# A change to a kernel

A Trainium2 kernel in raw Bass. Each change is traced through the code before it is run; then its result is given, and at the end why.

## The inputs

The reference program's inputs, by name, type and shape:

~~~text
L0_attn_x: float32 [16, 512, 128]
L0_attn_Wq: float32 [128, 128]
L0_attn_bq: float32 [128]
L0_attn_Wk: float32 [128, 128]
L0_attn_bk: float32 [128]
L0_attn_Wv: float32 [128, 128]
L0_attn_bv: float32 [128]
L0_attn_Wo: float32 [128, 128]
L0_attn_bo: float32 [128]
L0_ffn_alpha: float32 []
L0_ffn_w_gate: float32 [128, 8]
L0_ffn_b_gate: float32 [8]
L0_ffn_W1m: float32 [128, 512]
L0_ffn_b1m: float32 [512]
L0_ffn_W2m: float32 [512, 128]
L0_ffn_b2m: float32 [128]
L0_ffn_W1e: float32 [8, 128, 512]
L0_ffn_b1e: float32 [8, 512]
L0_ffn_W2e: float32 [8, 512, 128]
L0_ffn_b2e: float32 [8, 128]
L0_c: float32 [16, 128]
L0_wmod: float32 [128, 768]
L1_attn_W_qkv: float32 [16, 128, 24]
L1_attn_W_out: float32 [16, 8, 128]
L1_ffn_wqkv: float32 [2, 128, 1536]
L1_ffn_q_scale: float32 [2, 64]
L1_ffn_k_scale: float32 [2, 64]
L1_ffn_wo: float32 [2, 512, 128]
L1_ffn_ln_g: float32 [2, 128]
L1_ffn_ln_b: float32 [2, 128]
L1_ffn_w1: float32 [2, 128, 682]
L1_ffn_b1: float32 [2, 682]
L1_ffn_w2: float32 [2, 341, 128]
L1_ffn_b2: float32 [2, 128]
L1_c: float32 [16, 128]
L1_wmod: float32 [128, 768]
L2_attn_Wq: float32 [128, 128]
L2_attn_Wk: float32 [128, 128]
L2_attn_Wv: float32 [128, 128]
L2_attn_Wo: float32 [128, 128]
L2_ffn_wg: float32 [128, 128]
L2_ffn_we: float32 [128, 128, 128]
L2_c: float32 [16, 128]
L2_wmod: float32 [128, 768]
L3_attn_wq: float32 [128, 128]
L3_attn_bq: float32 [128]
L3_attn_wk: float32 [128, 128]
L3_attn_bk: float32 [128]
L3_attn_wv: float32 [128, 128]
L3_attn_bv: float32 [128]
L3_attn_wo: float32 [128, 128]
L3_attn_bo: float32 [128]
L3_ffn_Wfc_s: float32 [128, 512]
L3_ffn_bfc_s: float32 [512]
L3_ffn_Wproj_s: float32 [512, 128]
L3_ffn_bproj_s: float32 [128]
L3_ffn_Wr: float32 [128, 8]
L3_ffn_Wfc: float32 [8, 128, 512]
L3_ffn_bfc: float32 [8, 512]
L3_ffn_Wproj: float32 [8, 512, 128]
L3_ffn_bproj: float32 [8, 128]
L3_c: float32 [16, 128]
L3_wmod: float32 [128, 768]
~~~

## The kernel

This version passes the check below. Parts that the changes do not touch are left out, as marked.

~~~python
from contextlib import ExitStack
import concourse.bass as bass
import numpy as np
from concourse import mybir
F32 = mybir.dt.float32
BF16 = mybir.dt.bfloat16
U32 = mybir.dt.uint32
I32 = mybir.dt.int32
ALU = mybir.AluOpType
ACT = mybir.ActivationFunctionType
AX = mybir.AxisListType.X
P = 128
B = 16
S = 512
# ... lines 15 to 21 left out
    def wait(self, eng, step, k):
        value = step * self.per + (k + self.credit)
        if isinstance(value, int) and value <= self.credit:
            return
        eng.wait_ge(self.sem, value)
# ... lines 27 to 41 left out
def load_shared(net, ctx):
    nc, d = net.nc, net.d
    def sb(name, shape, dt=F32):
        return ctx.enter_context(nc.sbuf_tensor(name, shape, dt))
    net.passed = nc.alloc_semaphore("passed")
    net.X = sb("X", [P, B, S])
    net.MOD = sb("MOD", [P, 4, 6, B])
    net.ident = sb("ident", [P, P])
    net.center = sb("center", [P, P])
    net.mean = sb("mean", [P, P])
    net.ident_b = sb("ident_b", [P, P], BF16)
    net.H = sb("H", [P, B, S])
    net.eps = sb("eps", [P, 1])
    net.w3 = sb("w3", [P, B * 3])
    net.chosen = sb("chosen", [1, B * 2], U32)
    net.mask_qk = sb("mask_qk", [P, P], BF16)
    net.select = sb("select", [P, 4, P], BF16)
def modulation_phase(net):
    nc, d = net.nc, net.d
    with ExitStack() as ctx:
        def sb(name, shape, dt=F32):
            return ctx.enter_context(nc.sbuf_tensor(name, shape, dt))
# ... lines 64 to 70 left out
        loaded = nc.alloc_semaphore("mod_loaded")
# ... lines 72 to 78 left out
        def _(sp):
# ... lines 80 to 82 left out
            sp.dma_start(net.center[:], d["k_center"]).then_inc(loaded, 16)
            sp.dma_start(net.mean[:], d["k_mean"]).then_inc(loaded, 16)
# ... lines 85 to 91 left out
            for b in range(0, B, 4):
                sp.dma_start(net.X[:, b:b + 4], d["xT"][:, b:b + 4]).then_inc(x_loaded, 16)
# ... lines 94 to 132 left out
def at_least(eng, sem, value):
    if not (isinstance(value, int) and value <= 0):
        eng.wait_ge(sem, value)
def norm_phase(net, name, layer, part, small=None):
    nc, X, H = net.nc, net.X, net.H
    if small is not None:
        X, H = net.H, net.N
    shift, scale = net.MOD[:, layer, 3 * part], net.MOD[:, layer, 3 * part + 1]
    GROUPS = B // 4
    with ExitStack() as ctx:
        def sb(n, shape, dt=F32):
            return ctx.enter_context(nc.sbuf_tensor(name + n, shape, dt))
        sq = sb("sq", [P, 8, S])
        xs = sb("xs", [P, B, S])
        dev = sb("dev", [P, 2, S])
        ones = sb("ones", [P, P])
        warm = sb("warm", [P, 1])
# ... lines 150 to 152 left out
        rstd = ctx.enter_context(nc.psum_tensor(name + "rstd", [P, 4, S], F32))
        filled = nc.alloc_semaphore(name + "filled")
        centered = nc.alloc_semaphore(name + "centered")
        taken = nc.alloc_semaphore(name + "taken")
        variance = nc.alloc_semaphore(name + "variance")
        deviation = nc.alloc_semaphore(name + "deviation")
        inverse = nc.alloc_semaphore(name + "inverse")
        spread = nc.alloc_semaphore(name + "spread")
        scaled = nc.alloc_semaphore(name + "scaled")
# ... lines 162 to 164 left out
        def _(pe):
            def center(b):
                at_least(pe, taken, b - 2)
                if small is None:
                    mm = nc.tensor.matmul(xc[:, b % 3], net.center[:], X[:, b], start=True, stop=True)
                else:
                    nc.tensor.matmul(xc[:, b % 3], net.split_center[:, 0], X[:, b], start=True, stop=False)
                    mm = nc.tensor.matmul(xc[:, b % 3, 1:S], net.split_center[:, 1], X[:, b, 0:S - 1], start=False, stop=True)
                mm.then_inc(centered, 1)
            def average(q):
                pe.wait_ge(taken, 4 * q + 4)
                at_least(pe, deviation, q)
                for j in range(4):
                    mm = nc.tensor.matmul(var[32 * j:32 * j + 32], net.mean[:, 0:32], sq[:, (4 * q + j) % 8], start=True, stop=True,
                                          tile_position=(0, 32 * j))
                    mm.then_inc(variance, 1)
            def broadcast(q):
                pe.wait_ge(filled, 1)
                pe.wait_ge(inverse, q + 1)
                at_least(pe, scaled, 4 * q)
                for j in range(4):
                    mm = nc.tensor.matmul(rstd[:, j], ones[32 * j:32 * j + 1], dev[32 * j:32 * j + 1, q % 2], start=True, stop=True)
                    mm.then_inc(spread, 1)
# ... lines 188 to 196 left out
        def _(act):
            act.wait_ge(filled, 1)
            nc.scalar.activation(warm[:], ones[:, 0:1], ACT.Sqrt)
            def root(q):
                act.wait_ge(variance, 4 * q + 4)
                at_least(act, spread, 4 * (q - 1))
                nc.scalar.activation(dev[:, q % 2], var[:], ACT.Sqrt, bias=net.eps[:, 0:1]).then_inc(deviation, 1)
            for b in range(B):
                act.wait_ge(centered, b + 1)
                at_least(act, variance, 4 * (b // 4 - 1))
                nc.scalar.activation(sq[:, b % 8], xc[:, b % 3], ACT.Square)
                nc.scalar.activation(xs[:, b], xc[:, b % 3], ACT.Copy).then_inc(taken, 1)
# ... lines 209 to 212 left out
        def _(dve):
            nc.vector.memset(ones[:], 1.0).then_inc(filled, 1)
            def invert(q):
                dve.wait_ge(deviation, q + 1)
                nc.vector.reciprocal(dev[:, q % 2], dev[:, q % 2]).then_inc(inverse, 1)
            def scale_by(q):
                for j in range(4):
                    b = 4 * q + j
                    dve.wait_ge(spread, b + 1)
                    dve.wait_ge(taken, b + 1)
                    at_least(dve, shifted, b - 3)
                    g = scale[:, b:b + 1] if small is None else net.ln[:, 0, small:small + 1]
                    nc.vector.scalar_tensor_tensor(h0[:, b % 4], rstd[:, j], g, xs[:, b], ALU.mult, ALU.mult).then_inc(scaled, 1)
# ... lines 226 to 233 left out
        def _(pool):
            for b in range(B):
                pool.wait_ge(scaled, b + 1)
                s = shift[:, b:b + 1] if small is None else net.ln[:, 1, small:small + 1]
                nc.gpsimd.tensor_tensor(H[:, b], h0[:, b % 4], s.broadcast_to([P, S]), ALU.add).then_inc(shifted, 1)
# ... lines 239 to 295 left out
def heads16_phase(net, name, layer, causal, rope, w_sum):
    nc, X, H, d = net.nc, net.X, net.H, net.d
    gate = net.MOD[:, layer, 2]
    scale = float(1.0 / np.sqrt(np.float32(DH8)))
    with ExitStack() as ctx:
        def sb(n, shape, dt=F32):
            return ctx.enter_context(nc.sbuf_tensor(name + n, shape, dt))
        def sig(n, per):
            return Signal(ctx, nc, name + n, per)
        NQK = 4 if rope else 2
# ... lines 306 to 308 left out
        bv = sb("bv", [P, 1])
        turn = sb("turn", [P, 2, S]) if rope else None
        wo = sb("wo", [P, P])
        bo = sb("bo", [P, 1])
        gbo = sb("gbo", [P, B])
# ... lines 314 to 320 left out
        prob = sb("prob", [P, st.ring, 2, S])
# ... lines 322 to 328 left out
        comp = sb("comp", [P, H16 * S // P])
        heads = sb("heads", [P, S])
        rs = None if w_sum else sb("rs", [P, S])
        hcopy = sb("hcopy", [P, S])
# ... lines 333 to 338 stand in the diff
        def has(b):
            return not isinstance(b, int) or 0 <= b < B
        def a_exists(e, i):
            return has({"a": i, "O": i - 3, "Q": i + 2}[e[0]])
# ... lines 343 to 345 left out
        for k in range(st.n):
            if k == st.o and not w_sum:
# ... lines 348 to 353 left out
                b_order.append(("V", 0))
            b_order += [("b", k, 0), ("b", k, 1)]
        made_a = Ring(2, a_order, a_exists, lambda e: 2 if e[0] == "a" else 1)
        used_a = Ring(2, a_order, a_exists, lambda e: 1)
# ... lines 358 to 364 stand in the diff
        bias_sum = nc.alloc_semaphore(name + "bias_sum")
        g_ready = nc.alloc_semaphore(name + "g_ready")
        pa_made = nc.alloc_semaphore(name + "pa_made")
        pa_used = nc.alloc_semaphore(name + "pa_used")
        pb_made = nc.alloc_semaphore(name + "pb_made")
        pb_used = nc.alloc_semaphore(name + "pb_used")
        parts = sig("parts", 2)
# ... lines 372 to 379 left out
        heads_in = sig("heads_in", 16 * (8 if w_sum else 1))
# ... lines 381 to 389 left out
        LOADS = 7 if not w_sum else 3
# ... lines 391 to 403 left out
        def _(sp):
            sp.dma_start(wqk[:], d[name + "wqk"].rearrange("j p n -> p j n")).then_inc(loaded, 16)
            sp.dma_start(wv[:], d[name + "wv"]).then_inc(loaded, 16)
            if w_sum:
                sp.dma_start(wo[:], d[name + "wo"]).then_inc(loaded, 16)
            else:
                sp.dma_start(bqk[:], d[name + "bqk"]).then_inc(loaded, 16)
                sp.dma_start(turn[:], d[name + "turn"].rearrange("a p n -> p a n")).then_inc(loaded, 16)
                sp.dma_start(wo[:], d[name + "wo"].rearrange("g (j x) n -> (g j) x n", j=4)[:, 0:DH8]).then_inc(loaded, 16)
                sp.dma_start(bo[:], d[name + "bo"]).then_inc(loaded, 16)
                sp.dma_start(bv[:], d[name + "bv"].rearrange("(p o) -> p o", o=1)).then_inc(loaded, 16)
            sp.wait_ge(filled, 3)
            def stack(b, par, g):
                at_least(sp, pb_made, slot_made(b - 2, st.per_group * (g + 1) - 1))
                for e in range(2):
                    of = slice(8 * e + 2 * g, 8 * e + 2 * g + 2)
                    for side, to in enumerate((QS, KS)):
                        sp.dma_start(to[64 * e:64 * e + TERMS, par, 2 * g:2 * g + 2], spill[par, side, :, of]).then_inc(stacked[g].sem, 16)
            def step(i, par):
# ... lines 423 to 443 left out
                if has(i - 2):
# ... lines 445 to 450 left out
                    if w_sum:
# ... lines 452 to 454 left out
                    else:
                        if has(b - 1):
                            at_least(sp, pa_made, made_a.upto(i, ("O", 0)))
# ... lines 458 to 460 left out
                        sp.dma_start(inverses.rearrange("h (q n) -> (h q) n", q=8), comp[:]).then_inc(inv_out.sem, 16)
                        inv_out.wait(sp, b, 16)
                        sp.dma_start(rs[:], inverses.unsqueeze(1).broadcast_to([H16, DH8, S])).then_inc(inv_in.sem, 16)
                if has(i + 1):
# ... lines 465 to 474 stand in the diff
                                             qkp[:, side, part if side == 0 else r]).then_inc(spilled.sem, 16)
# ... lines 476 to 485 stand in the diff
                done = []
                for which, of, c0, c1, to in pieces:
                    for e in range(2):
                        rows = slice(64 * e, 64 * e + 64)
                        out = bank(e).rearrange("p (k c) -> p k c", c=P)[:, k0:diagonals[-1] // P + 1:by, to:to + c1 - c0]
                        piece = net.select[rows, of, c0:c1].unsqueeze(1).broadcast_to([64, len(diagonals), c1 - c0])
                        done.append(nc.tensor.matmul(out, net.select[rows, which], piece, start=False, stop=which == pieces[-1][0]))
                return done[-2:]
            def a_pair(b, i, par, k):
                bank = 2 * made_a.slot(par, ("a", k))
                at_least(pe, pa_used, used_a.before(i, ("a", k)))
# ... lines 497 to 509 left out
            def b_pair(b, i, par, k, s):
# ... lines 511 to 521 left out
                if causal:
                    done = mask(lambda e: PB[:, bank[e]], [c for pr, t, c in st.b[k]], [(0, 3, 64, 128, 0), (1, 3, 0, 128, 0)])
                for mm in done[-2:]:
                    mm.then_inc(pb_made, 1)
            def pv_pack(b, par, g, t, need, half):
# ... lines 527 to 529 left out
                at_least(pe, pb_used, ring_b.upto(b + later, ("b", at, 1)))
                if t == 0 and half != 1:
                    c_raw.wait(pe, b, g)
                for j in range(4):
                    pr, e = 2 * g + j // 2, j % 2
                    k, c = st.where[pr, t]
                    mm = nc.tensor.matmul(PO[32 * j:32 * j + 32, first:last], V[:, par, t, 8 * e + pr],
                                          prob[:, k % st.ring, e, c + first - q0:c + last - q0],
                                          start=(t == 0 and half != 1), stop=(t == (2 if causal else 3) and half != 0), tile_position=(0, 32 * j))
# ... lines 539 to 544 stand in the diff
                        at_least(pe, pb_used, ring_b.before(i, ("M", 0)))
                        m_split.wait(pe, i - 1, 1)
                        for t in range(NT):
                            mm = nc.tensor.matmul(PB[0:TERMS, k, t * P:(t + 1) * P], mp[:, t].rearrange("p r h -> p (r h)"), net.ident_b[:],
                                                  start=True, stop=True)
                        mm.then_inc(pb_made, 1)
                    if s == st.o and has(i - 3) and not w_sum:
                        at_least(pe, pa_used, used_a.before(i, ("O", 0)))
                        c_norm.wait(pe, i - 3, 1)
                        nc.tensor.matmul(PA[:, 2 * made_a.slot(par, ("O", 0))], wo[:], heads[:], start=True, stop=True).then_inc(pa_made, 1)
# ... lines 555 to 561 stand in the diff
                        h_here.wait(pe, i, 1)
                        for t in range(NT):
                            mm = nc.tensor.matmul(PB[:, k, t * P:(t + 1) * P], hcopy[:, t * P:(t + 1) * P], wv[:], start=True, stop=True)
                        mm.then_inc(pb_made, 1)
# ... lines 566 to 577 left out
        def _(act):
            def evacuate(b, par, g):
                pv_done.wait(act, b, 16 * (g + 1))
                raw_out.wait(act, b - 2, 64)
                nc.scalar.activation(cn[:, par, g], PO[:], ACT.Copy).then_inc(c_raw.sem, 1)
# ... lines 583 to 587 left out
            def step(i, par):
                for s in range(st.n):
                    if s == st.m and has(i - 1):
                        at_least(act, pb_made, ring_b.upto(i, ("M", 0)))
                        m_rows.wait(act, i - 2, 96)
                        nc.scalar.activation(mt[:], PB[0:TERMS, ring_b.slot(0, ("M", 0))], ACT.Copy).then_inc(pb_used, 1)
                    if s == st.v and has(i):
                        at_least(act, pb_made, ring_b.upto(i, ("V", 0)))
                        act.wait_ge(v_filled, 1)
                        pv_done.wait(act, i - 2, 64)
                        nc.scalar.activation(V[:, par, :, :, 0:DH8].rearrange("p t h dd -> p (t h) dd"),
                                             PB[:, ring_b.slot(0, ("V", 0))].rearrange("p (t h dd) -> p (t h) dd", t=NT, dd=DH8),
                                             ACT.Copy).then_inc(pb_used, 1)
                    b, k = (i - 2, s - st.lead + st.n) if s < st.lead else (i - 1, s - st.lead)
                    if has(b):
                        pv_done.wait(act, b, free_of(k))
                        for e in range(2):
                            at_least(act, pb_made, ring_b.upto(i, ("b", s, e)))
                            nc.scalar.activation(prob[:, k % st.ring, e], PB[:, ring_b.slot(0, ("b", s, e))], ACT.Exp,
                                                 scale=scale).then_inc(pb_used, 1)
                    for g in range(G):
                        later, at = st.place(st.evacuate[g])
                        if at == s and has(i - later):
                            evacuate(i - later, (par + later) % 2, g)
            steps(act, step)
        @block.gpsimd
# ... lines 614 to 619 stand in the diff
                    spilled.wait(pool, b - 1, 192)
                q, pt = qk[:, side], qkp[:, side]
                stand_alone(net, pool)
                if rope:
                    part_chain.link(pool, nc.gpsimd.tensor_tensor(q, q, t2[:, side], ALU.add))
# ... lines 625 to 629 left out
                nc.gpsimd.tensor_tensor(pt[:, 2], q, pt[:, 1], ALU.subtract).then_inc(parts.sem, 1)
            def step(i, par):
                if isinstance(i, int) and i == -1:
                    nc.gpsimd.memset(V[:], 1.0).then_inc(v_filled, 1)
# ... lines 634 to 639 stand in the diff
                    x = X[:, i - 2]
                    if isinstance(i, int) and i == 2:
                        pool.wait_ge(g_ready, 1)
                    nc.gpsimd.tensor_tensor(x, x, col(gbo, i - 2).broadcast_to([P, S]), ALU.add).then_inc(biased.sem, 1)
# ... lines 644 to 647 left out
                if has(i - 2):
                    heads_in.wait(pool, i - 2, heads_in.per)
                    if w_sum:
                        inverted.wait(pool, i - 2, 1)
                        out, by = heads[:].rearrange("p (dd l) -> p dd l", dd=DH8), comp[:].unsqueeze(1).broadcast_to([P, DH8, 64])
                    else:
                        inv_in.wait(pool, i - 2, 16)
                        out, by = heads[:], rs[:]
                    stand_alone(net, pool)
                    nc.gpsimd.tensor_tensor(out, out, by, ALU.mult).then_inc(c_norm.sem, 1)
# ... lines 658 to 670 stand in the diff
                side = n // 2 if rope else n
                parts.wait(dve, b - 1, side + 1)
                at_least(dve, pa_made, made_a.upto(i, ("Q", n)))
                of = PA[:, 2 * made_a.slot(par, ("Q", n))]
                if rope:
                    to = qk[:, side] if n % 2 == 0 else t2[:, side]
                    nc.vector.scalar_tensor_tensor(to, of, bqk[:, n:n + 1], turn[:, n % 2], ALU.add, ALU.mult).then_inc(pa_used, 1)
                else:
                    nc.vector.tensor_copy(qk[:, side], of).then_inc(pa_used, 1)
            def step(i, par):
                for s in range(st.n):
                    if s == st.o and not w_sum and has(i - 3):
                        x = X[:, i - 3]
                        at_least(dve, pa_made, made_a.upto(i, ("O", 0)))
                        biased.wait(dve, i - 3, 1)
                        nc.vector.scalar_tensor_tensor(x, PA[:, 2 * made_a.slot(par, ("O", 0))], col(gate, i - 3), x,
                                                       ALU.mult, ALU.add).then_inc(pa_used, 1)
# ... lines 688 to 693 stand in the diff
                        nc.vector.scalar_tensor_tensor(x, heads[:].rearrange("p (dd l) -> p l dd", dd=DH8), col(gbo, i - 3), x,
                                                       ALU.mult, ALU.add).then_inc(x_done.sem, 1)
                    if s == st.r and has(i - 2):
                        sums_in.wait(dve, i - 2, 16)
                        nc.vector.reciprocal(comp[:], comp[:]).then_inc(inverted.sem, 1)
                    if has(i):
                        bank = 2 * made_a.slot(par, ("a", s))
                        at_least(dve, pa_made, made_a.upto(i, ("a", s)))
                        if causal:
                            pr, t, _ = st.a[s][0]
                            to = halves[:, pr // 2] if t == 1 else blocks[:, 3 - t, pr]
                            of = PA[:, bank:bank + 2].rearrange("p e (k c) -> p e k c", c=P)
                            nc.vector.tensor_reduce(to, of, AX, ALU.max).then_inc(pa_used, 1)
                        else:
                            pr, t, _ = st.a[s][0]
                            nc.vector.tensor_reduce(neg[:, t, pr], PA[:, bank:bank + 2], AX, ALU.max, negate=True).then_inc(pa_used, 1)
# ... lines 710 to 743 left out
def route_batches_phase(net):
    nc, d = net.nc, net.d
    with ExitStack() as ctx:
        def sb(n, shape, dt=F32):
            return ctx.enter_context(nc.sbuf_tensor("r0_" + n, shape, dt))
# ... lines 749 to 764 left out
        loaded = nc.alloc_semaphore("r0_loaded")
# ... lines 766 to 768 left out
        exped = nc.alloc_semaphore("r0_exped")
# ... lines 770 to 796 left out
        def _(dve):
# ... lines 798 to 802 left out
            nc.vector.tensor_reduce(hm[:], net.H[:], AX, ALU.add).then_inc(means, 1)
# ... lines 804 to 814 left out
def mlp_phase(net, name, layer, NU):
    nc, X, H, d = net.nc, net.X, net.H, net.d
    gate = net.MOD[:, layer, 5]
    with ExitStack() as ctx:
        def sb(n, shape, dt=F32):
            return ctx.enter_context(nc.sbuf_tensor(name + n, shape, dt))
        w1 = sb("w1", [P, NU, F4 * P])
        w2 = sb("w2", [P, NU, F4, P])
        bias = sb("bias", [P, NU, F4 + 1])
# ... lines 824 to 827 left out
        loaded = nc.alloc_semaphore(name + "loaded")
# ... lines 829 to 842 left out
        def _(sp):
            sp.dma_start(w1[:, 0], d[name + "w1m"]).then_inc(loaded, 16)
            sp.dma_start(w2[:, 0], d[name + "w2m"].rearrange("(t p) n -> p t n", p=P)).then_inc(loaded, 16)
            sp.dma_start(bias[:, 0], d[name + "bm"]).then_inc(loaded, 16)
            def batch(b, par):
                for k in range(2):
# ... lines 849 to 854 left out
                    sp.dma_start(bias[:, 1 + k], d[name + "be"][bass.ds(e, 1)].rearrange("o p n -> (o p) n")).then_inc(fetched[k].sem, 16)
            batches(sp, batch)
        @block.tensor
        def _(pe):
            pe.wait_ge(loaded, 48)
            def up(b, par, u):
                if u:
                    fetched[u - 1].wait(pe, b, 48)
                for k in range(F4):
                    act_done.wait(pe, b, F4 * (u - 1) + k + 1)
                    nc.tensor.matmul(ph[:, k], w1[:, u, k * P:(k + 1) * P], H[:, b], start=True, stop=True).then_inc(fc.sem, 1)
# ... lines 866 to 882 left out
        def _(act):
            act.wait_ge(loaded, 48)
            def batch(b, par):
                for u in range(NU):
# ... lines 887 to 890 left out
                    for k in range(F4):
                        fc.wait(act, b, F4 * u + k + 1)
                        nc.scalar.activation(hid[:, slot, k], ph[:, k], ACT.Gelu_apprx_tanh,
                                             bias=bias[:, u, k:k + 1]).then_inc(act_done.sem, 1)
            batches(act, batch)
        @block.vector
        def _(dve):
            dve.wait_ge(loaded, 48)
            def batch(b, par):
                for u in range(NU):
# ... lines 901 to 908 left out
                    nc.vector.scalar_tensor_tensor(X[:, b], t[:], col(gate, b), X[:, b], ALU.mult, ALU.add).then_inc(added.sem, 1)
            batches(dve, batch)
def wide_head_phase(net, name, layer):
    nc, X, H, d = net.nc, net.X, net.H, net.d
    gate = net.MOD[:, layer, 2]
    scale = float(P ** -0.5)
    with ExitStack() as ctx:
        def sb(n, shape, dt=F32):
            return ctx.enter_context(nc.sbuf_tensor(name + n, shape, dt))
        def psum(n, shape):
            return ctx.enter_context(nc.psum_tensor(name + n, shape, F32))
        def sem(n):
            return nc.alloc_semaphore(name + n)
# ... lines 922 to 928 left out
        prob = sb("prob", [P, 2, NT, S])
        pt = sb("pt", [P, 2, NT, S])
        PJ, PA, PT, PO = (psum(n, [P, 2, S]) for n in ("PJ", "PA", "PT", "PO"))
        loaded, w_turned, w_here, w_made, w_ready = (sem(n) for n in ("loaded", "w_turned", "w_here", "w_made", "w_ready"))
# ... lines 933 to 941 left out
        def _(pe):
# ... lines 943 to 948 left out
            nc.tensor.matmul(PO[:, 0, P:2 * P], wT[:, 2], w[:, 3], start=True, stop=True).then_inc(w_made, 1)
# ... lines 950 to 996 left out
        def _(act):
# ... lines 998 to 1007 left out
            def exp(b, t):
# ... lines 1009 to 1011 left out
                nc.scalar.activation(prob[:, b % 2, t, 0:n], PA[:, t % 2, 0:n], ACT.Exp, scale=scale,
                                     bias=neg[:, b % 2, t:t + 1], accum_out=total[:, b % 2, t:t + 1]).then_inc(exped, 1)
# ... lines 1014 to 1063 left out
def slot_experts_phase(net):
    nc, d, X, H = net.nc, net.d, net.X, net.H
    gate = net.MOD[:, 2, 5]
# ... lines 1067 to 1069 left out
    with ExitStack() as ctx:
        def sb(n, shape, dt=F32):
            return ctx.enter_context(nc.sbuf_tensor("f2_" + n, shape, dt))
        def psum(n, shape):
            return ctx.enter_context(nc.psum_tensor("f2_" + n, shape, F32))
        def sem(n):
            return nc.alloc_semaphore("f2_" + n)
        wg = sb("wg", [P, E128])
        kf = sb("kf", [P, 2, P])
        tri, ones = sb("tri", [P, P], BF16), sb("ones", [P, P], BF16)
# ... lines 1080 to 1083 left out
        before = sb("before", [P, 2, E128], BF16)
# ... lines 1085 to 1097 left out
        PT = psum("PT", [P, 2, S])
        PR = psum("PR", [P, 2, S])
        PB = psum("PB", [P, S])
# ... lines 1101 to 1355 left out
def token_experts_phase(net):
    nc, d, X, H = net.nc, net.d, net.X, net.H
# ... lines 1358 to 1362 left out
    gate = net.MOD[:, 3, 5]
    with ExitStack() as ctx:
        def sb(n, shape, dt=F32):
            return ctx.enter_context(nc.sbuf_tensor("f3_" + n, shape, dt))
        def psum(n, shape):
            return ctx.enter_context(nc.psum_tensor("f3_" + n, shape, F32))
        def sem(n):
            return nc.alloc_semaphore("f3_" + n)
        wr = sb("wr", [P, E8])
        kf = sb("kf", [P, 2, P])
        tri, ones = sb("tri", [P, P], BF16), sb("ones", [P, P], BF16)
# ... lines 1374 to 1403 left out
        PO = psum("PO", [P, 2, S])
        PT = psum("PT", [P, 2, S])
# ... lines 1406 to 1568 left out
        def _(act):
# ... lines 1570 to 1597 left out
            def gelu(i):
# ... lines 1599 to 1603 left out
                for q in range(2):
                    act.wait_ge(e_up, 2 * i + q + 1)
                    for k in (2 * q, 2 * q + 1):
                        ins = nc.scalar.activation(hid[:, i % 2, k, 0:TS], PH[:, 2 * (i % 2) + q, (k % 2) * TS:(k % 2 + 1) * TS], ACT.Gelu_apprx_tanh,
                                                   bias=w1c[:, i % 2, F4 * P + k:F4 * P + k + 1])
# ... lines 1609 to 1780 left out
PAIRS = INNER // P
GLU = 3
def local_attention_phase(net, name, l):
    nc, H, d = net.nc, net.H, net.d
    UN = NT * PAIRS
    with ExitStack() as ctx:
        def sb(n, shape, dt=F32):
            return ctx.enter_context(nc.sbuf_tensor(name + n, shape, dt))
        def psum(n, shape):
            return ctx.enter_context(nc.psum_tensor(name + n, shape, F32))
# ... lines 1791 to 1793 left out
        wo = sb("wo", [P, PAIRS, P])
# ... lines 1795 to 1810 left out
        prob = sb("prob", [P, 4, 2, 2 * P])
        pt = sb("pt", [P, 2, 2, 2, P])
        c = sb("c", [P, PAIRS, S])
        PJ = psum("PJ", [P, 2, S])
        PA = psum("PA", [P, 2, 2, S])
        PT = psum("PT", [P, 4, P])
        PO = psum("PO", [P, PAIRS, P])
        loaded = nc.alloc_semaphore(name + "loaded")
        filled = nc.alloc_semaphore(name + "filled")
# ... lines 1820 to 1828 left out
        scaled = sig("scaled", NT)
# ... lines 1830 to 1862 left out
        def _(sp):
# ... lines 1864 to 1870 left out
            def shift(b, par):
# ... lines 1872 to 1882 left out
        def _(pe):
# ... lines 1884 to 1920 left out
            def context(b, par, u):
# ... lines 1922 to 1925 left out
                for kt in range(0 if t else 1, 2):
                    for e in range(2):
                        h = 2 * hp + e
                        mm = nc.tensor.matmul(PO[e * DH64:(e + 1) * DH64, hp], v[:, par, t - 1 + kt, h * DH64:(h + 1) * DH64],
                                              pt[:, u % 2, e, kt], start=(kt == 0 or t == 0), stop=(kt == 1),
                                              tile_position=(0, e * DH64))
# ... lines 1932 to 1972 left out
        def _(act):
            def square(b, t):
                projected.wait(act, b, t + 1)
                summed.wait(act, b, t)
                nc.scalar.activation(sq[:].rearrange("p a h n -> p a (h n)"), PJ[:], ACT.Square).then_inc(squared.sem, 1)
# ... lines 1978 to 2015 left out
        def _(pool):
# ... lines 2017 to 2028 left out
            def scale(b, t):
# ... lines 2030 to 2034 left out
                nc.gpsimd.tensor_tensor(x, x, ss[:, t].unsqueeze(2).broadcast_to([P, 2 * H8, DH64]), ALU.mult).then_inc(scaled.sem, 1)
# ... lines 2036 to 2048 left out
        def _(dve):
            for par in range(2):
                nc.vector.memset(hs[64:P, par, 0:1], 0.0).then_inc(filled, 1)
            dve.wait_ge(loaded, 80)
            for a in range(2):
                for j in range(2):
                    ins = nc.vector.tensor_tensor(tab[:, a, j], tab[:, a, j], lens[:, a, j].unsqueeze(1).broadcast_to([P, NT, DH64]), ALU.mult)
                    if j:
                        ins.then_inc(filled, 1)
            nc.vector.tensor_copy(band[:], bandf[:]).then_inc(filled, 3)
            dve.wait_ge(filled, 9)
# ... lines 2060 to 2072 left out
            def lengths(b, t):
                squared.wait(dve, b, t + 1)
                scaled.wait(dve, b - 1, t + 1)
# ... lines 2076 to 2079 left out
            def maximum(b, u):
                c0 = WINDOW if u >= PAIRS else P
                scored.wait(dve, b, 2 * u + 2)
                nc.vector.tensor_reduce(neg[:, u % 4], PA[:, u % 2, :, c0:2 * P], AX, ALU.max, negate=True).then_inc(maxed.sem, 1)
            def invert(b, u):
                exped.wait(dve, b, 2 * u + 2)
                nc.vector.reciprocal(inv[:, u % 4], total[:, u % 4]).then_inc(inverted.sem, 1)
            def context_out(b, t):
                pv_done.wait(dve, b, PAIRS * (t + 1))
                y_done.wait(dve, b - 1, t + 1)
                nc.vector.tensor_copy(c[:, :, t * P:(t + 1) * P], PO[:]).then_inc(c_out.sem, 1)
# ... lines 2091 to 2125 left out
def glu_phase(net, name, l, last):
    nc, X, H, N, d = net.nc, net.X, net.H, net.N, net.d
    gate = net.MOD[:, 1, 5]
    with ExitStack() as ctx:
        def sb(n, shape, dt=F32):
            return ctx.enter_context(nc.sbuf_tensor(name + n, shape, dt))
# ... lines 2132 to 2139 left out
        loaded = nc.alloc_semaphore(name + "loaded")
# ... lines 2141 to 2147 left out
        if not last:
            zero = sb("zero", [P, 2048])
            zeroed, cleared = nc.alloc_semaphore(name + "zeroed"), nc.alloc_semaphore(name + "cleared")
# ... lines 2151 to 2158 left out
        def _(sp):
# ... lines 2160 to 2163 left out
            if not last:
                sp.wait_ge(zeroed, 1)
# ... lines 2166 to 2193 left out
        def _(act):
            act.wait_ge(loaded, 64)
            def batch(b, par):
                down_done.wait(act, b - 2, 1)
                for j in range(GLU):
                    up_g.wait(act, b, j + 1)
                    nc.scalar.activation(g[:, par, j], pg[:, j], ACT.Gelu, bias=b1[:, GLU + j:GLU + j + 1]).then_inc(gelued.sem, 1)
            batches(act, batch)
        @block.vector
        def _(dve):
            dve.wait_ge(loaded, 64)
            def add(b, par):
# ... lines 2206 to 2208 left out
                if last:
                    added.wait(dve, b, 1)
                    nc.vector.scalar_tensor_tensor(X[:, b], h, col(gate, b), X[:, b], ALU.mult, ALU.add).then_inc(x_done.sem, 1)
# ... lines 2212 to 2221 left out
        if not last:
            @block.gpsimd
            def _(pool):
                nc.gpsimd.memset(zero[:], 0.0).then_inc(zeroed, 1)
# ... lines 2226 to 2228 left out
        net.split_center = ctx.enter_context(nc.sbuf_tensor("split_center", [P, 2, P], F32))
        net.ln = ctx.enter_context(nc.sbuf_tensor("f1_ln", [P, 2, 2], F32))
# ... lines 2231 to 2272 left out
def build(nc, d):
    net = Net()
    net.nc, net.d = nc, d
    nc.disable_value_cache = True
    with ExitStack() as ctx:
        load_shared(net, ctx)
        net.buf = nc.dram_tensor("slots_in", [E128 * CAP, P], F32, kind="Internal").ap()
        net.ybuf = nc.dram_tensor("slots_out", [E128 * CAP, P], F32, kind="Internal").ap()
        net.xbuf = nc.dram_tensor("tokens_in", [78 * TS, P], F32, kind="Internal").ap()
        net.xout = nc.dram_tensor("tokens_out", [78 * TS, P], F32, kind="Internal").ap()
# ... lines 2283 to 2290 stand in the diff
        with nc.cleanup_on_exit():
# ... lines 2292 to 2299 stand in the diff
            norm_phase(net, "n1b_", 1, 1)
        small_transformer_phases(net)
        with nc.cleanup_on_exit():
            norm_phase(net, "n2a_", 2, 0)
        with nc.cleanup_on_exit():
            wide_head_phase(net, "a2_", 2)
        with nc.cleanup_on_exit():
# ... lines 2307 to 2314 stand in the diff
            norm_phase(net, "n3b_", 3, 1)
        with nc.cleanup_on_exit():
            token_experts_phase(net)
def constants():
    f = np.float32
# ... lines 2320 to 2337 left out
    center = (np.eye(P) - 1.0 / P).astype(f)
# ... lines 2339 to 2355 left out
def laid_out(x):
# ... lines 2357 to 2368 left out
    for n, l, t, picks in (("a0_", 0, "L0_attn_W", (even, odd)), ("a3_", 3, "L3_attn_w", (same, swap))):
        w = {c: a[t + c] if l == 0 else a[t + c].T for c in "qkvo"}
        bias = {c: a[f"L{l}_attn_b{c}"] for c in "qkvo"}
# ... lines 2372 to 2392 left out
~~~

## The check

Each version is built for the chip and then run in the instruction-level simulator with its race detector on. The run must end, and the outputs must be finite and agree with the reference within bounds. A version can fail by a data race, a semaphore race, a deadlock, NaN or inf, wrong values, a read of memory that it has not written, or a refusal by the build. The simulator fills memory that was never written with NaN and refuses most reads of bytes that still belong to an earlier tile.

## Change 1, to the kernel above

~~~diff
--- before.py
+++ after.py
@@ -333,6 +333,15 @@
         PA = ctx.enter_context(nc.psum_tensor(name + "PA", [P, 4, S], F32))
         PB = ctx.enter_context(nc.psum_tensor(name + "PB", [P, 3, S], F32))
         PO = ctx.enter_context(nc.psum_tensor(name + "PO", [P, S], F32))
+        ones = sb("ones", [P, P])
+        warm = sb("warm", [P, 1])
+        shift, grow = net.MOD[:, layer, 0], net.MOD[:, layer, 1]
+        def square(b):
+            return prob[:, b // 2 % 4, b % 2]
+        def dev(q):
+            return prob[:, 4, q % 2]
+        def rstd(j):
+            return PA[:, 1 + 2 * (j % 2)]
         spill = nc.dram_tensor(name + "spill", [2, 2, TERMS, H16, S], BF16, kind="Internal").ap()
         raw = nc.dram_tensor(name + "raw", [2, H16, DH8 + 1, S], F32, kind="Internal").ap()
         inverses = nc.dram_tensor(name + "inverses", [H16, S], F32, kind="Internal").ap()
@@ -358,7 +367,16 @@
         ring_b = Ring(3, b_order, b_exists, lambda e: 1)
         assert len(b_order) % 3 == 0
         loaded = nc.alloc_semaphore(name + "loaded")
-        zeroed = nc.alloc_semaphore(name + "zeroed")
+        ones_there = nc.alloc_semaphore(name + "ones_there")
+        centered = nc.alloc_semaphore(name + "centered")
+        taken = nc.alloc_semaphore(name + "taken")
+        variance = nc.alloc_semaphore(name + "variance")
+        deviation = nc.alloc_semaphore(name + "deviation")
+        inverse = nc.alloc_semaphore(name + "inverse")
+        spread = nc.alloc_semaphore(name + "spread")
+        scaled = nc.alloc_semaphore(name + "scaled")
+        shifted_pool = nc.alloc_semaphore(name + "shifted_pool")
+        shifted_act = nc.alloc_semaphore(name + "shifted_act")
         filled = nc.alloc_semaphore(name + "filled")
         v_filled = nc.alloc_semaphore(name + "v_filled")
         bias_done = nc.alloc_semaphore(name + "bias_done")
@@ -465,10 +483,10 @@
                     stack(i + 1, 1 - par, 1)
                 if has(i + 2):
                     b = i + 2
-                    parts.wait(sp, b, 2)
                     for g in (2, 3):
                         stacked[g].wait(sp, b - 2, 64)
                     for side in range(2):
+                        parts.wait(sp, b, side + 1)
                         for t0, n, part in TERM_RUNS:
                             for r in range(n):
                                 sp.dma_start(spill[par, side, (t0 + r) * 8:(t0 + r + 1) * 8].rearrange("dd h n -> h dd n"),
@@ -476,10 +494,54 @@
             steps(sp, step)
         @block.tensor
         def _(pe):
-            pe.wait_ge(loaded, 16 * LOADS)
-            nc.tensor.matmul(PB[:, 0, 0:1], wo[:], net.mean[:, 0:1] if w_sum else bv[:], start=True, stop=True).then_inc(bias_done, 1)
-            pe.wait_ge(g_ready, 1)
-            pe.wait_ge(filled, 3)
+            def center(b):
+                at_least(pe, taken, b - 2)
+                nc.tensor.matmul(PB[:, b % 3], net.center[:], X[:, b], start=True, stop=True).then_inc(centered, 1)
+            def average(q):
+                pe.wait_ge(taken, 4 * q + 4)
+                at_least(pe, deviation, q)
+                for j in range(4):
+                    nc.tensor.matmul(PO[32 * j:32 * j + 32], net.mean[:, 0:32], square((4 * q + j) % 8), start=True, stop=True,
+                                     tile_position=(0, 32 * j)).then_inc(variance, 1)
+            def broadcast(q):
+                if q == 0:
+                    pe.wait_ge(ones_there, 1)
+                pe.wait_ge(inverse, q + 1)
+                for j in range(4):
+                    at_least(pe, scaled, 4 * q + j - 1)
+                    nc.tensor.matmul(rstd(j), ones[32 * j:32 * j + 1], dev(q)[32 * j:32 * j + 1], start=True, stop=True).then_inc(spread, 1)
+            def bias_product():
+                pe.wait_ge(loaded, 16 * LOADS)
+                pe.wait_ge(scaled, 3)
+                nc.tensor.matmul(PA[:, 1, 0:1], wo[:], net.mean[:, 0:1] if w_sum else bv[:], start=True, stop=True).then_inc(bias_done, 1)
+            def norm_among(i, n):
+                if (i, n) == (-2, 1):
+                    center(8)
+                    center(9)
+                    center(10)
+                if (i, n) == (-2, 0):
+                    pe.wait_ge(g_ready, 1)
+                    broadcast(1)
+                    center(11)
+                    average(2)
+                if (i, n) == (-1, 1):
+                    center(12)
+                    center(13)
+                    center(14)
+                if (i, n) == (-1, 0):
+                    broadcast(2)
+                    center(15)
+                    average(3)
+                    broadcast(3)
+            for b in range(4):
+                center(b)
+            average(0)
+            for b in range(4, 7):
+                center(b)
+            broadcast(0)
+            center(7)
+            average(1)
+            bias_product()
             def mask(bank, diagonals, pieces):
                 k0 = diagonals[0] // P
                 by = (diagonals[-1] - diagonals[0]) // P or 1
@@ -539,6 +601,13 @@
                     if half:
                         mm.then_inc(pv_done.sem, 1)
             def step(i, par):
+                if isinstance(i, int) and i == 0:
+                    pe.wait_ge(filled, 3)
+                    pe.wait_ge(taken, B)
+                    pe.wait_ge(deviation, 4)
+                    pe.wait_ge(scaled, B)
+                    pe.wait_ge(shifted_act, B - 4)
+                    pe.wait_ge(shifted_pool, 4)
                 for s in range(st.n):
                     if s == st.m and has(i - 1):
                         k = ring_b.slot(0, ("M", 0))
@@ -555,7 +624,11 @@
                     for n, at in enumerate(st.q):
                         if s == at and has(i + 2):
                             at_least(pe, pa_used, used_a.before(i, ("Q", n)))
+                            if isinstance(i, int) and i < 0 and n == 0:
+                                pe.wait_ge(shifted_pool, i + 3)
                             nc.tensor.matmul(PA[:, 2 * made_a.slot(par, ("Q", n))], wqk[:, n], H[:, i + 2], start=True, stop=True).then_inc(pa_made, 1)
+                            if isinstance(i, int) and i < 0:
+                                norm_among(i, NQK - 1 - n)
                     if s == st.v and has(i):
                         k = ring_b.slot(0, ("V", 0))
                         at_least(pe, pb_used, ring_b.before(i, ("V", 0)))
@@ -614,6 +687,9 @@
         def _(pool):
             nc.gpsimd.memset(KS[96:128, 0], 1.0).then_inc(filled, 1)
             nc.gpsimd.memset(KS[96:128, 1], 1.0).then_inc(filled, 1)
+            for b in range(4):
+                pool.wait_ge(scaled, b + 1)
+                nc.gpsimd.tensor_tensor(H[:, b], H[:, b], shift[:, b:b + 1].broadcast_to([P, S]), ALU.add).then_inc(shifted_pool, 1)
             def split(b, i, side):
                 at_least(pool, pa_used, used_a.upto(i, ("Q", 2 * side + 1 if rope else side)))
                 if side == 0:
@@ -634,6 +710,9 @@
                 if has(i):
                     if has(i - 1):
                         at_least(pool, pb_made, ring_b.upto(i - 1, ("V", 0)))
+                    if isinstance(i, int) and i == 0:
+                        pool.wait_ge(shifted_pool, 4)
+                        pool.wait_ge(shifted_act, B - 4)
                     stand_alone(net, pool)
                     nc.gpsimd.tensor_copy(hcopy[:], H[:, i]).then_inc(h_here.sem, 1)
                 if not w_sum and has(i - 2):
@@ -658,13 +737,35 @@
             steps(pool, step)
         @block.vector
         def _(dve):
+            def invert(q):
+                dve.wait_ge(deviation, q + 1)
+                nc.vector.reciprocal(dev(q), dev(q)).then_inc(inverse, 1)
+            def scale_by(q):
+                for j in range(4):
+                    b = 4 * q + j
+                    dve.wait_ge(spread, b + 1)
+                    dve.wait_ge(taken, b + 1)
+                    nc.vector.scalar_tensor_tensor(H[:, b], rstd(j), grow[:, b:b + 1], H[:, b], ALU.mult, ALU.mult).then_inc(scaled, 1)
+            def norm_among(i, n):
+                if (i, n) == (-2, 0):
+                    invert(1)
+                    scale_by(1)
+                if (i, n) == (-1, NQK // 2 - 1):
+                    invert(2)
+                if (i, n) == (-1, 0):
+                    scale_by(2)
+                    invert(3)
+                    scale_by(3)
+            nc.vector.memset(ones[:], 1.0).then_inc(ones_there, 1)
             nc.vector.memset(KS[32:64], 1.0).then_inc(filled, 1)
+            invert(0)
+            scale_by(0)
             dve.wait_ge(loaded, 16 * LOADS)
             dve.wait_ge(bias_done, 1)
             if w_sum:
-                nc.vector.tensor_scalar(gbo[:], gate, PB[:, 0, 0:1], float(P), ALU.mult, ALU.mult).then_inc(g_ready, 1)
+                nc.vector.tensor_scalar(gbo[:], gate, PA[:, 1, 0:1], float(P), ALU.mult, ALU.mult).then_inc(g_ready, 1)
             else:
-                nc.vector.tensor_tensor(bo[:], bo[:], PB[:, 0, 0:1], ALU.add).then_inc(bias_sum, 1)
+                nc.vector.tensor_tensor(bo[:], bo[:], PA[:, 1, 0:1], ALU.add).then_inc(bias_sum, 1)
                 dve.wait_ge(bias_sum, 1)
                 nc.vector.tensor_scalar(gbo[:], gate, bo[:, 0:1], None, ALU.mult).then_inc(g_ready, 1)
             def lay_out(b, i, par, n):
@@ -688,6 +789,8 @@
                     for n, at in enumerate(st.q):
                         if s == at and has(i + 2):
                             lay_out(i + 2, i, par, n)
+                            if isinstance(i, int) and i < 0:
+                                norm_among(i, NQK - 1 - n)
                     if s == st.o and w_sum and has(i - 3):
                         x = X[:, i - 3].rearrange("p (l dd) -> p l dd", dd=DH8)
                         c_norm.wait(dve, i - 3, 1)
@@ -2283,8 +2386,6 @@
         with nc.cleanup_on_exit():
             modulation_phase(net)
         with nc.cleanup_on_exit():
-            norm_phase(net, "n0a_", 0, 0)
-        with nc.cleanup_on_exit():
             heads16_phase(net, "a0_", 0, causal=True, rope=True, w_sum=False)
         with nc.cleanup_on_exit():
             norm_phase(net, "n0b_", 0, 1)
@@ -2292,8 +2393,6 @@
             route_batches_phase(net)
         with nc.cleanup_on_exit():
             mlp_phase(net, "f0_", 0, 3)
-        with nc.cleanup_on_exit():
-            norm_phase(net, "n1a_", 1, 0)
         with nc.cleanup_on_exit():
             heads16_phase(net, "a1_", 1, causal=True, rope=False, w_sum=True)
         with nc.cleanup_on_exit():
@@ -2307,8 +2406,6 @@
             norm_phase(net, "n2b_", 2, 1)
         with nc.cleanup_on_exit():
             slot_experts_phase(net)
-        with nc.cleanup_on_exit():
-            norm_phase(net, "n3a_", 3, 0)
         with nc.cleanup_on_exit():
             heads16_phase(net, "a3_", 3, causal=False, rope=True, w_sum=False)
         with nc.cleanup_on_exit():
~~~

### Trace

1. The hunks in order.
- 333: adds SBUF `ones` [P, P] and `warm` [P, 1], the views `shift`/`grow`, and helpers placing squares in `prob[:, 0..3]`, deviations in `prob[:, 4, 0..1]` and rstd in PA banks 1 and 3.
- 358: drops `zeroed`; adds ten semaphores, `ones_there` through `shifted_act`.
- 465: the SP `parts` wait moves inside the side loop.
- 476: the PE prologue is replaced by `center`, `average`, `broadcast`, `bias_product` and `norm_among`, using PB banks 0..2, PO and PA banks 1 and 3.
- 539 and 555: PE step waits at i = 0, and normalisation work among the Q matmuls.
- 614 and 634: Pool shifts batches 0..3; `hcopy` gains waits.
- 658 and 688: DVE inverts, scales and takes the bias product from PA bank 1.
- 2283, 2292, 2307: three `norm_phase` calls (n0a, n1a, n3a) go.

2. The line arithmetic shows whether any hunk lies in the ACT block. Hunk 555 starts at old 555, new 624, offset 69; it has four added lines, so the offset becomes 73. Hunk 614 starts at new 687, and 687 − 614 = 73. No line therefore changes net between old 562 and old 613. The ACT function `def _(act):` stands at old 578 and its `steps(act, step)` at 612. It is untouched by the diff.

3. Which work did ACT do in the removed phase? In `norm_phase` the ACT loop wrote `sq` by `ACT.Square`, wrote `xs` by `ACT.Copy` with `.then_inc(taken, 1)`, and its `root` wrote `dev` with `.then_inc(deviation, 1)`. In `norm_phase` those names are local to that function. `heads16_phase` now allocates its own `taken`, `deviation` and `shifted_act`, as fresh names in its own scope.

4. Increments of the new semaphores, name by name:
- `ones_there`: DVE memset of `ones`.
- `centered`: PE `center`.
- `variance`: PE `average`.
- `inverse`: DVE `invert`.
- `spread`: PE `broadcast`.
- `scaled`: DVE `scale_by`.
- `shifted_pool`: Pool, batches 0..3.
- `taken`: no added line increments it.
- `deviation`: no added line increments it.
- `shifted_act`: no added line increments it.

Could an unprinted, unchanged line increment them? Those lines belong to the passing version, in which `heads16_phase` had none of these semaphores allocated under these names in this function. The printed ACT work increments only `c_raw`, `pb_used` and the like; 583 to 587 are left out, but they predate the names.

5. The PE prologue, run by hand:
- `center(0)`: `at_least(pe, taken, -2)`; value ≤ 0, no wait. Matmul into PB bank 0, `centered` = 1.
- `center(1)`: value −1, no wait. PB bank 1, `centered` = 2.
- `center(2)`: value 0, no wait. PB bank 2, `centered` = 3.
- `center(3)`: value 1, so `pe.wait_ge(taken, 1)`.

`taken` is 0 and nothing raises it. The loop `for b in range(4): center(b)` contains trip b = 3 unconditionally, so PE stops there on every schedule. Everything behind on that queue, `average(0)`, `bias_product()` and all of `steps`, stays unissued.

6. Can any other engine free it? DVE issues the two memsets, then `invert(0)` waits `deviation` ≥ 1, which is never raised. Pool does two KS memsets, then `pool.wait_ge(scaled, 1)`; `scaled` comes only from `scale_by`, behind DVE's stuck wait. ACT's first batch work at i = 0 waits on `pb_made`, which PE raises only in `step`. SP waits `filled` ≥ 3: two from Pool plus one from DVE, which is met; its spill of batch 0 then waits on `parts`, raised by Pool's split, which is behind Pool's stuck wait. The whole first phase stands still.

7. Does something fail before that point? Accesses up to the stop: PE reads `net.center` and X, both loaded in the earlier `modulation_phase`, and writes three different PB banks. No engine reads those banks before PE's later increments, so no bank conflict under the Trainium skill's PSUM rule of one engine per bank and quadrant. The KS memsets cover partitions 96:128 on Pool and 32:64 on DVE, disjoint. `ones` is written by DVE and first read by `broadcast`, which is not reached. No race precedes the stop.

8. Build matters. PSUM is PA 4 + PB 3 + PO 1 = 8 banks, unchanged. SBUF grows by 512 + 4 bytes per partition; the total cannot be formed from the printed lines. `prob[:, 4, ...]` needs `st.ring` ≥ 5, and the value is on left-out lines. `zeroed` is removed; no printed line of `heads16_phase` uses it, and the left-out lines are not guessed at. A left-out use would be a name error at build, which stays a residual possibility.

9. Operand legality of the added instructions. The `average` matmul writes 32 partitions at 32j with `tile_position=(0, 32 * j)`, as the column tile requires. `broadcast` takes both operands from partition 32j. `scale_by` has one PSUM tensor input, `rstd(j)`, and one SBUF input H. Pool's shift reads H and MOD, both SBUF, so the rule against Pool touching PSUM holds. `bias_product` waits `scaled` ≥ 3 before PA bank 1 is reused, j = 2 being bank 1's last reader, so that order is sound.

10. Other consequences of the missing ACT part, were the waits absent: `square(b)`, `dev(q)` and H would be read with nothing of this phase's normalisation in them. Also `pe.wait_ge(shifted_act, B - 4)` at i = 0 asks for 12 from a semaphore with no increment, as does Pool's wait before `hcopy[:]` at i = 0. These lie behind the first stop and only repeat the same fault.

11. Weighing. The certain fault is `center(3)` waiting on `taken` ≥ 1 with no producer, with DVE equally stuck at `deviation` ≥ 1; this holds on every schedule and is met in the first attention phase. The possible build refusals (`zeroed`, ring size) rest on unseen lines and rank below. The forecast is a hang.

Verdict before the run: it deadlocks (chance of passing: 3 in 100).

### Result

The version deadlocked.

~~~text
DeadlockException: Deadlock detected!
simulate(): machine quiescent with 42 timeline(s) still parked — deadlock:
  core 0 I-181: parked on SemWait { wait: SyncWait { sync_type: semaphore, id: 121, ant_name: Some("a0_parts"), wait_mode: sem_ge_imm, wait_value: Some(1), wait_reg: None }, receive_overhead_ns: 0 }
  core 0 I-5668: parked on SemWait { wait: SyncWait { sync_type: semaphore, id: 119, ant_name: Some("a0_pb_made"), wait_mode: sem_ge_imm, wait_value: Some(1), wait_reg: None }, receive_overhead_ns: 4 }
  core 0 I-7642: parked on SemWait { wait: SyncWait { sync_type: semaphore, id: 109, ant_name: Some("a0_scaled"), wait_mode: sem_ge_imm, wait_value: Some(1), wait_reg: None }, receive_overhead_ns: 35 }
  core 0 I-8235: parked on SemWait { wait: SyncWait { sync_type: semaphore, id: 106, ant_name: Some("a0_deviation"), wait_mode: sem_ge_imm, wait_value: Some(1), wait_reg: None }, receive_overhead_ns: 7 }
  core 0 I-936: parked on SemWait { wait: SyncWait { sync_type: semaphore, id: 104, ant_name: Some("a0_taken"), wait_mode: sem_ge_imm, wait_value: Some(1), wait_reg: None }, receive_overhead_ns: 29 }
[cut]
~~~

## Trying a fix

Steps 4 to 6 found it: PE is parked on `a0_taken` ≥ 1, DVE on `a0_deviation` ≥ 1, Pool on `a0_scaled` ≥ 1, ACT on `a0_pb_made` ≥ 1 and SP on `a0_parts` ≥ 1 in the cut message. ACT must supply squares, copies, roots and twelve shifts.

~~~diff
--- before.py
+++ after.py
@@ -650,4 +650,20 @@
         @block.scalar
         def _(act):
+            act.wait_ge(ones_there, 1)
+            nc.scalar.activation(warm[:], ones[:, 0:1], ACT.Sqrt)
+            def root(q):
+                act.wait_ge(variance, 4 * q + 4)
+                at_least(act, spread, 4 * (q - 1))
+                nc.scalar.activation(dev(q), PO[:], ACT.Sqrt, bias=net.eps[:, 0:1]).then_inc(deviation, 1)
+            for b in range(B):
+                act.wait_ge(centered, b + 1)
+                at_least(act, variance, 4 * (b // 4 - 1))
+                nc.scalar.activation(square(b % 8), PB[:, b % 3], ACT.Square)
+                nc.scalar.activation(H[:, b], PB[:, b % 3], ACT.Copy).then_inc(taken, 1)
+                if b % 4 == 3:
+                    root(b // 4)
+            for b in range(4, B):
+                act.wait_ge(scaled, b + 1)
+                nc.scalar.activation(H[:, b], H[:, b], ACT.Identity, bias=shift[:, b:b + 1]).then_inc(shifted_act, 1)
             def evacuate(b, par, g):
                 pv_done.wait(act, b, 16 * (g + 1))
~~~

ACT now raises `taken` to 16, `deviation` to 4 and `shifted_act` to 12. Each root follows four copies, which `average(q)` needs, and precedes `broadcast(q)`. The shifts follow the last root, so they cannot hold one up, and ACT has no printed work before i = 0. No memory is added. The risks are the left-out ACT lines 583 to 587, the `Identity` name, and a race in reused `prob` or PSUM that the deadlock hid; they weigh less than the closed chain. Chance of passing: 84 in 100.

The patched version failed with a data race.

~~~text
RaceCondition: Serialization hazard (Pool instruction with Q7 core 0 writing SBUF partitions 96-111 then Pool instruction with Q7 core 6 writing SBUF partitions 96-111): the earlier instruction is Pool instruction #6 and engine Pool is only synchronized with Pool instructions through #4 when the current instruction issues; two Q7 cores both reading, or both writing, the same 16 SBUF partitions at the same time can corrupt data and hang the Pool engine (seen on trn2 hardware). Make the Pool engine wait for the earlier instruction's completion before it issues the current one.
Earlier instruction:
I-7732 :  PL Memset out=[dt.bfloat16@a0_KS_set+790528:[[8192, 32], [1, 4096]]] mode=Const constant=16256  update:S[a0_filled]++1
Current instruction:
[cut]
~~~

### A second try, on top of the first

The first try's cause was right: the deadlock is gone and a race that it hid now shows. I-7732 is a Pool memset of `KS` from partition 96, so its core 0 writes 96-111. The current instruction is cut. Likely it is the first added Pool shift, `nc.gpsimd.tensor_tensor(H[:, b], ...)` over 128 partitions, whose core 6 writes the same sixteen. Before it Pool waits only for `scaled`, which DVE raises without waiting for either memset, so Pool instruction #6 may still run. The shift loop of the change set this off. Pool must first see both memsets' increments of `filled`. Together with DVE's one they make 3, so a wait for 3 covers both and DVE's needs nothing of Pool. Once before the loop is enough, since all four shifts split the cores alike.

~~~diff
--- before.py
+++ after.py
@@ -704,4 +704,5 @@
             nc.gpsimd.memset(KS[96:128, 0], 1.0).then_inc(filled, 1)
             nc.gpsimd.memset(KS[96:128, 1], 1.0).then_inc(filled, 1)
+            pool.wait_ge(filled, 3)
             for b in range(4):
                 pool.wait_ge(scaled, b + 1)
~~~

Both memsets raise `filled` on completion and DVE issues its own `KS` memset before `invert(0)`, so the count of 3 is reached without Pool's shifts and closes the hazard with no new deadlock. Later printed Pool work in this phase starts at partition 0. The risk is a further race that this stop hid, in the ACT squares and roots in `prob`, the in-place `H` writes or the reused PSUM banks, or a fault in the two later attention phases. Chance of passing: 80 in 100.

The patched version passed the check.

The run confirms both patches: the chain of waits now ends, and the Pool race is gone. The patched version was not run on a chip. It cures both faults. `filled` at 3 also covers DVE's `KS` memset, which that queue already issues before `scale_by(0)`. The twelve ACT shifts stand behind `root(3)`, so they come after all squares and roots, which the semaphores alone do not ask for. The current instruction of the race message is cut; that it was a Pool shift is inferred from its core 6 on partitions 96 to 111 and from the pass. The `warm` lines were not tested alone.

## Why change 1 failed

A wait needs a producer; the rule comes from the code. Before the change, `norm_phase` had its own ACT block, which raised that phase's `taken` and `deviation`. The Trainium skill's page on debugging hangs names unsatisfiable semaphore waits as a usual cause, so a chip would hang as well (not run).

The second fault has its own rule. In a Pool compute instruction the Q7 cores are counted from the operand's start partition, and two cores must not both read, or both write, the same 16 partitions at once. The Trainium skill's GPSIMD page adds that consecutive Pool instructions are no barrier between cores, so a wait that covers the earlier one's completion, or an explicit drain, has to stand between two such instructions. Before the change the shifts ran in `norm_phase`, a phase apart from the `KS` memsets. The hazard is real on trn2.

The trace in hindsight. Steps 2 to 6 decided the first fault, and they hold: the offset of 73 lines shows the ACT block unchanged, the inventory finds three semaphores without increments, and `center(3)` needs `taken` at 1. Step 4 leaned on left-out lines not incrementing the new names; the first run bears that out for `taken` and `deviation`. The doubts of step 8, a leftover use of `zeroed`, the ring size and SBUF space, are settled because the program was built and simulated. The patched version raises `shifted_act` once for each of batches 4 to 15, which gives the 12 of step 10.

The trace did not look behind the stop for the Pool race. Step 7 compared the `KS` memsets with each other, and step 9 checked the Pool shift's memories, but neither compared the cores that serve partitions 96 to 111 in the memset and in the shift.

To carry over. When a phase is folded into another, list each new semaphore with its incrementing line on every engine that the removed phase used, and check whether the diff touches that engine's block at all. Where the merge sets Pool instructions side by side so that different cores read, or write, the same 16 partitions, as overlapping operands with different start partitions can, look for a completion wait between them.
